# A change to a kernel

A Trainium2 kernel in Tile for eight cores. Each change is traced through the code before it is run; then its result is given, and at the end why.

## The reference

~~~python
import numpy as np
import jax
import jax.numpy as jnp
def _softmax(x, axis=-1):
    return jax.nn.softmax(x, axis=axis)
def _gelu(x):
    return jax.nn.gelu(x, approximate=True)
def _silu(x):
    return jax.nn.silu(x)
def _sigmoid(x):
    return jax.nn.sigmoid(x)
def _layernorm(x, axis=-1, eps=1e-05):
    m = jnp.mean(x, axis=axis, keepdims=True)
    v = jnp.var(x, axis=axis, keepdims=True)
    return (x - m) / jnp.sqrt(v + eps)
def _scatter_add(tgt, idx, src, axis=0):
    return tgt.at[idx].add(src)
def _segment_sum(src, seg, n):
    return jax.ops.segment_sum(src, seg, n)
kernel_name = 'mk_xattn_ffn_d1_seqx_r4_3efd0d'
def setup_float32(seed: int=0):
    np.random.seed(seed)
    _w = jnp.asarray
    def _rec_inputs():
        import jax
        import jax.numpy as jnp
        _rk = jax.random.key(0)
        x = -0.0002928 + 1 * jax.random.normal(jax.random.fold_in(_rk, 1), (8, 256, 256), jnp.float32)
        _lenS = 256 - jax.random.randint(jax.random.fold_in(_rk, 7), (8,), 0, max(1, 256 // 4) + 1, jnp.int32)
        _lenS2 = 120 - jax.random.randint(jax.random.fold_in(_rk, 8), (8,), 0, max(1, 120 // 4) + 1, jnp.int32)
        _ctx_1024P = jax.random.normal(jax.random.fold_in(_rk, 11), (8, 16, 256), jnp.float32)
        _ctx_1024c = jax.random.dirichlet(jax.random.fold_in(_rk, 511), 0.3 * jnp.ones((16,), jnp.float32), (8, 120))
        _ctx_1024t = jnp.einsum('bsk,bkd->bsd', _ctx_1024c, _ctx_1024P)
        _ctx_1024t = _ctx_1024t * jax.lax.rsqrt(jnp.mean(jnp.square(_ctx_1024t)) + 1e-12) * 0.953939
        ctx_1024 = -1.39393e-06 + 0.999914 * (_ctx_1024t + 0.3 * jax.random.normal(jax.random.fold_in(_rk, 611), (8, 120, 256), jnp.float32))
        return (x, ctx_1024)
    x, ctx_1024 = _rec_inputs()
    def _L0_xattn_setup():
        import jax, jax.numpy as jnp
        import numpy as np
        H = 16
        D = 64
        key = jax.random.key(0)
        ks = jax.random.split(key, 11)
        b, n, dm = (2, 512, 256)
        s = 1.0 / np.sqrt(dm)
        return {'q': jax.random.normal(ks[0], (b, n, dm), jnp.float32), 'k': jax.random.normal(ks[1], (b, n, dm), jnp.float32), 'v': jax.random.normal(ks[2], (b, n, dm), jnp.float32), 'Wq': jax.random.normal(ks[3], (dm, H * D), jnp.float32) * s, 'bq': jax.random.normal(ks[4], (H * D,), jnp.float32) * 0.01, 'Wk': jax.random.normal(ks[5], (dm, H * D), jnp.float32) * s, 'bk': jax.random.normal(ks[6], (H * D,), jnp.float32) * 0.01, 'Wv': jax.random.normal(ks[7], (dm, H * D), jnp.float32) * s, 'bv': jax.random.normal(ks[8], (H * D,), jnp.float32) * 0.01, 'Wo': jax.random.normal(ks[9], (H * D, dm), jnp.float32) * s, 'bo': jax.random.normal(ks[10], (dm,), jnp.float32) * 0.01}
    _L0_xattn_all = _L0_xattn_setup()
    _L0_xattn_in = {k: v for k, v in _L0_xattn_all.items() if k in ('Wq', 'bq', 'Wk', 'bk', 'Wv', 'bv', 'Wo', 'bo')}
    del _L0_xattn_all
    def _L0_ffn_setup():
        import jax, jax.numpy as jnp
        import numpy as np
        QMAX = 127.0
        def _ste_round(v):
            return v + jax.lax.stop_gradient(jnp.round(v) - v)
        def _act_fake_quant(x, clip_factor):
            scale = jax.nn.sigmoid(clip_factor) * jnp.max(jnp.abs(x)) / QMAX
            return jnp.clip(_ste_round(x / scale), -QMAX - 1.0, QMAX) * scale
        def _weight_fake_quant(w):
            scale = jnp.max(jnp.abs(w), axis=1, keepdims=True) / QMAX
            return jnp.clip(_ste_round(w / scale), -QMAX - 1.0, QMAX) * scale
        key = jax.random.key(0)
        k1, k2, k3, k4 = jax.random.split(key, 4)
        B, S, H, I = (8, 2048, 256, 704)
        return {'x': jax.random.normal(k1, (B, S, H), dtype=jnp.float32), 'clip_x': jnp.full((1,), 4.0, dtype=jnp.float32), 'clip_down': jnp.full((1,), 4.0, dtype=jnp.float32), 'w_gate': jax.random.normal(k2, (I, H), dtype=jnp.float32) * 0.02, 'w_up': jax.random.normal(k3, (I, H), dtype=jnp.float32) * 0.02, 'w_down': jax.random.normal(k4, (H, I), dtype=jnp.float32) * 0.02}
    _L0_ffn_all = _L0_ffn_setup()
    _L0_ffn_in = {k: v for k, v in _L0_ffn_all.items() if k in ('clip_x', 'clip_down', 'w_gate', 'w_up', 'w_down')}
    del _L0_ffn_all
    return {'x': x, 'ctx_1024': ctx_1024, 'L0_xattn_Wq': _L0_xattn_in['Wq'], 'L0_xattn_bq': _L0_xattn_in['bq'], 'L0_xattn_Wk': _L0_xattn_in['Wk'], 'L0_xattn_bk': _L0_xattn_in['bk'], 'L0_xattn_Wv': _L0_xattn_in['Wv'], 'L0_xattn_bv': _L0_xattn_in['bv'], 'L0_xattn_Wo': _L0_xattn_in['Wo'], 'L0_xattn_bo': _L0_xattn_in['bo'], 'L0_ffn_clip_x': _L0_ffn_in['clip_x'], 'L0_ffn_clip_down': _L0_ffn_in['clip_down'], 'L0_ffn_w_gate': _L0_ffn_in['w_gate'], 'L0_ffn_w_up': _L0_ffn_in['w_up'], 'L0_ffn_w_down': _L0_ffn_in['w_down']}
def reference_float32(x, ctx_1024, L0_xattn_Wq, L0_xattn_bq, L0_xattn_Wk, L0_xattn_bk, L0_xattn_Wv, L0_xattn_bv, L0_xattn_Wo, L0_xattn_bo, L0_ffn_clip_x, L0_ffn_clip_down, L0_ffn_w_gate, L0_ffn_w_up, L0_ffn_w_down):
    import jax
    import jax.numpy as jnp
    def _L0_xattn_ref(q, k, v, Wq, bq, Wk, bk, Wv, bv, Wo, bo):
        import jax, jax.numpy as jnp
        import numpy as np
        H = 16
        D = 64
        b, n_q, _ = q.shape
        n_k = k.shape[1]
        qh = (q @ Wq + bq).reshape(b, n_q, H, D)
        kh = (k @ Wk + bk).reshape(b, n_k, H, D)
        vh = (v @ Wv + bv).reshape(b, n_k, H, D)
        scores = jnp.einsum('bnhd,bmhd->bhnm', qh, kh)
        causal = jnp.triu(jnp.ones((n_q, n_k), dtype=bool), k=1)
        scores = jnp.where(causal, -jnp.inf, scores)
        att = jax.nn.softmax(scores / np.sqrt(D).astype(np.float32), axis=-1)
        att_out = jnp.einsum('bhnm,bmhd->bnhd', att, vh).reshape(b, n_q, H * D)
        return att_out @ Wo + bo
    def _L0_ffn_ref(x, clip_x, clip_down, w_gate, w_up, w_down):
        import jax, jax.numpy as jnp
        import numpy as np
        QMAX = 127.0
        def _ste_round(v):
            return v + jax.lax.stop_gradient(jnp.round(v) - v)
        def _act_fake_quant(x, clip_factor):
            scale = jax.nn.sigmoid(clip_factor) * jnp.max(jnp.abs(x)) / QMAX
            return jnp.clip(_ste_round(x / scale), -QMAX - 1.0, QMAX) * scale
        def _weight_fake_quant(w):
            scale = jnp.max(jnp.abs(w), axis=1, keepdims=True) / QMAX
            return jnp.clip(_ste_round(w / scale), -QMAX - 1.0, QMAX) * scale
        xq = _act_fake_quant(x, clip_x[0])
        gate = jnp.einsum('bsh,ih->bsi', xq, _weight_fake_quant(w_gate))
        up = jnp.einsum('bsh,ih->bsi', xq, _weight_fake_quant(w_up))
        h = _act_fake_quant(jax.nn.silu(gate) * up, clip_down[0])
        return jnp.einsum('bsi,hi->bsh', h, _weight_fake_quant(w_down))
    x = x + _L0_xattn_ref(_layernorm(x, axis=-1), ctx_1024, ctx_1024, L0_xattn_Wq, L0_xattn_bq, L0_xattn_Wk, L0_xattn_bk, L0_xattn_Wv, L0_xattn_bv, L0_xattn_Wo, L0_xattn_bo)
    x = x + _L0_ffn_ref(_layernorm(x, axis=-1), L0_ffn_clip_x, L0_ffn_clip_down, L0_ffn_w_gate, L0_ffn_w_up, L0_ffn_w_down)
    return x
_drawn_inputs = setup_float32
def setup_float32(seed=0):
    import zlib
    import numpy as np
    out = dict(_drawn_inputs(seed))
    spreads = {}
    factors = {'L0_xattn_bq': 8.0,
     'L0_xattn_bk': 8.0,
     'L0_xattn_bv': 4.433,
     'L0_xattn_bo': 8.0,
     'L0_ffn_w_gate': 2.881,
     'L0_ffn_w_up': 2.764,
     'L0_ffn_w_down': 2.705}
    for name, (base, spread) in spreads.items():
        noise = np.random.default_rng([zlib.crc32(name.encode()), seed]).standard_normal(out[name].shape)
        drawn = base * np.exp(spread * noise) if base else spread * noise
        out[name] = jnp.asarray(drawn.astype(out[name].dtype))
    for name, factor in factors.items():
        out[name] = (out[name] * factor).astype(out[name].dtype)
    return out
def setup_inputs():
    return {k: jnp.asarray(v).astype(jnp.bfloat16) for k, v in setup_float32(0).items()}
def reference(**inputs):
    out = reference_float32(**{k: v.astype(jnp.float32) for k, v in inputs.items()})
    return jax.tree.map(lambda v: v.astype(jnp.bfloat16), out)
~~~

## The kernel

This version passes the check below.

~~~python
from concourse import bass, mybir
from concourse.replica_groups import get_cc_xor_peer_info
F32 = mybir.dt.float32
BF16 = mybir.dt.bfloat16
FP16 = mybir.dt.float16
ALU = mybir.AluOpType
ACTF = mybir.ActivationFunctionType
AX = mybir.AxisListType
ENG = mybir.EngineType
ALL = ("core_a", "core_b", "hbm")
NEG = -1.0e30
MAGIC = 12582912.0
PIPE = {ENG.PE, ENG.DVE, ENG.Activation, ENG.Pool}
HMAGIC = 1536.0
NQ, NK, DM, NH, HD, NI = 256, 120, 256, 16, 64, 704
NT = 6
GU = 2 * 2 * 88
PAY = GU + NT * 32
ORDER = """
xtr K1 xcp K0 kc1:ACT Q0 kc0:DVE K2 wre wsc wcl Q1 qc0:ACT S10 kc2:ACT S00 qc1:ACT Q2 qc2:ACT M10 M00 S11 D10
S01 M11 T10 M01 S02 E00 D11 S12 C10 M02 V0 E01 M12 E02 D12 Q3 T01 vc0:DVE W1 wc1:DVE qc3:ACT T00 C00:DVE W0
C01:ACT wc0:ACT T11 C11 S03 cx A0 M03 E03 V1 N0 T02 C02:DVE S13 M13 vc1:ACT A1 T03 T12 N1 C12 B0 bc0:DVE B1 A2
C03:ACT D13 A30 N30 bc1:ACT T13 C13 O0 N2 A31 B2 N31 O1 B30 bc30:DVE bc2:ACT B31 bc31:ACT O2 O31 O30
""".split()
def input_shard_spec():
    return {
        "x": (ALL, None, None),
        "ctx_1024": (ALL, None, None),
        "L0_ffn_w_gate": (ALL, None),
        "L0_ffn_w_up": (ALL, None),
        "L0_ffn_w_down": (ALL, None),
    }
def kernel(tc, ins, outs):
    nc = tc.nc
    V, S, G, T = nc.vector, nc.scalar, nc.gpsimd, nc.tensor
    out = outs[0]
    with (
        tc.sbuf_pool(name="sb", bufs=1) as sb,
        tc.sbuf_pool(name="wk", bufs=2) as wk,
        tc.psum_pool(name="ps", bufs=6) as ps,
        tc.psum_pool(name="ps1", bufs=1) as ps1,
    ):
        gath = [sb.tile([128, 8, DM], BF16, name=f"gath{qt}") for qt in range(2)]
        every = sb.tile([128, 8, PAY], FP16, name="every")
        mx1 = sb.tile([1, 8, 1], F32, name="mx1")
        mx2 = sb.tile([1, 8, 1], F32, name="mx2")
        with tc.collective(
            replica_groups=[list(range(8))],
            shared_outs=[gath[0][:], gath[1][:], every[:], mx1[:], mx2[:]],
            sems=5,
        ) as cc:
            body(tc, nc, V, S, G, T, ins, out, sb, wk, ps, ps1, cc, gath, every, mx1, mx2)
def body(tc, nc, V, S, G, T, ins, out, sb, wk, ps, ps1, cc, gath, every, mx1, mx2):
    s_w, s_1, s_2, *s_o = cc.sems
    x = sb.tile([128, 2, DM], BF16, name="x")
    ctx = sb.tile([NK, DM], BF16, name="ctx")
    wq = sb.tile([128, 2, 1024], BF16, name="wq")
    wkk = sb.tile([128, 2, 1024], BF16, name="wkk")
    wv = sb.tile([128, 2, 1024], BF16, name="wv")
    wo = sb.tile([128, 8, DM], BF16, name="wo")
    wgu = sb.tile([88, 2, DM], BF16, name="wgu")
    wd = sb.tile([32, NI], BF16, name="wd")
    bq = sb.tile([1, 1024], BF16, name="bq")
    bv = sb.tile([1, 1024], BF16, name="bv")
    bo = sb.tile([1, DM], BF16, name="bo")
    clip = sb.tile([1, 2], BF16, name="clip")
    def wld(eng, t, src, c0, c1):
        eng.dma_start(
            out=t[:, :, c0:c1],
            in_=src.rearrange("(k p) n -> p k n", p=128)[:, :, c0:c1],
        )
    def row(eng, dst, src):
        eng.dma_start(out=dst, in_=src.rearrange("(a n) -> a n", a=1))
    nc.sync.dma_start(out=x[:], in_=ins["x"][0].rearrange("(t p) d -> p t d", p=128))
    nc.scalar.dma_start(out=ctx[:], in_=ins["ctx_1024"][0])
    nc.sync.dma_start(out=wgu[:, 0, :], in_=ins["L0_ffn_w_gate"][:, :])
    nc.sync.dma_start(out=wgu[:, 1, :], in_=ins["L0_ffn_w_up"][:, :])
    nc.sync.dma_start(out=wd[:], in_=ins["L0_ffn_w_down"][:, :])
    wld(nc.sync, wq, ins["L0_xattn_Wq"], 0, 512)
    wld(nc.scalar, wkk, ins["L0_xattn_Wk"], 0, 512)
    row(nc.sync, bq[:], ins["L0_xattn_bq"])
    wld(nc.scalar, wkk, ins["L0_xattn_Wk"], 512, 1024)
    wld(nc.sync, wq, ins["L0_xattn_Wq"], 512, 1024)
    row(nc.sync, bv[:], ins["L0_xattn_bv"])
    wld(nc.sync, wv, ins["L0_xattn_Wv"], 0, 1024)
    nc.sync.dma_start(out=wo[:], in_=ins["L0_xattn_Wo"].rearrange("(t p) n -> p t n", p=128))
    row(nc.sync, bo[:], ins["L0_xattn_bo"])
    row(nc.sync, clip[:, 0:1], ins["L0_ffn_clip_x"])
    row(nc.sync, clip[:, 1:2], ins["L0_ffn_clip_down"])
    ident = sb.tile([128, 128], BF16, name="ident")
    identf = sb.tile([128, 128], F32, name="identf")
    identh = sb.tile([128, 128], FP16, name="identh")
    mask1 = sb.tile([128, NK], BF16, name="mask1")
    kbd = sb.tile([128, 8, 2, NK], FP16, name="kbd")
    vv = sb.tile([NK, NH, HD + 1], FP16, name="vv")
    onesb = sb.tile([1, 256], BF16, name="onesb")
    eps = sb.tile([128, 1], F32, name="eps")
    hmag = sb.tile([128, 1], F32, name="hmag")
    half = sb.tile([128, 2], F32, name="half")
    nmag = sb.tile([128, 128], FP16, name="nmag")
    warm = sb.tile([128, 512], BF16, name="warm")
    crow = sb.tile([1, 2, 128], F32, name="crow")
    wgt = sb.tile([128, 4, 768], FP16, name="wgt")
    h = sb.tile([128, NT, NQ], FP16, name="h")
    am2 = sb.tile([128, 4], F32, name="am2")
    qd = sb.tile([32, NT * 128], FP16, name="wdq")
    ctxT = sb.tile([128, 2, NK], BF16, name="ctxT")
    xT = sb.tile([128, 2, NQ], FP16, name="xT")
    qT = sb.tile([128, 8, NQ], FP16, name="qT")
    attT = sb.tile([128, 8, NQ], FP16, name="attT")
    with tc.manual_schedule(engines=PIPE):
        V.memset(warm[:], 0.0)
        V.memset(onesb[:], 1.0)
        V.memset(crow[:], 1.0)
        V.memset(vv[:, :, HD : HD + 1], 1.0)
        V.memset(am2[:], 0.0)
        V.memset(hmag[:], HMAGIC)
        V.memset(eps[:], 1e-5)
        V.memset(nmag[:], -HMAGIC)
        G.memset(ident[:], 1.0)
        G.affine_select(ident[:], ident[:], [[-1, 128]], ALU.is_equal, 0.0, base=0, channel_multiplier=1)
        G.memset(half[:], -0.5)
        V.tensor_copy(identh[:], ident[:])
        V.memset(kbd[0:64, :, 1, :], 0.0)
        V.memset(kbd[64:128, :, 0, :], 0.0)
        V.tensor_copy(identf[:], ident[:])
        G.memset(mask1[:], 0.0)
        G.affine_select(mask1[:], mask1[:], [[-1, NK]], ALU.is_ge, NEG, base=0, channel_multiplier=1)
        G.memset(qd[:, 704:768], 0.0)
        V.memset(wgt[:, :, 704:768], 0.0)
        S.preload_act_table(ACTF.Sqrt)
        def keep_warm(n, tag, cols=512):
            p = ps.tile([128, 512], F32, name="pw", tag=tag)
            for i in range(n):
                T.matmul(p[:, 0:cols], warm[:, 0:128], warm[:, 0:cols], start=True, stop=True)
        keep_warm(8, "u")
        def stats(mv, st, xs):
            for t in range(2):
                V.bn_stats(st[:, t, :], xs[t])
            for t in range(2):
                V.bn_aggr(mv[:, t, :], st[:, t, :])
        def rstd(rs, mv, ve):
            G.tensor_scalar(ve[:], mv[:, :, 1], 1e-5, 1.0, ALU.add, ALU.mult)
            G.tensor_tensor(rs[:], ve[:], half[:], ALU.pow)
        st1 = sb.tile([128, 2, 6], F32, name="st1")
        mv1 = sb.tile([128, 2, 2], F32, name="mv1")
        rs1 = sb.tile([128, 2], F32, name="rs1")
        ve1 = sb.tile([128, 2], F32, name="ve1")
        xn = sb.tile([128, 2, DM], FP16, name="xn")
        stats(mv1, st1, [x[:, 0, :], x[:, 1, :]])
        S.activation(ve1[:], mv1[:, :, 1], ACTF.Sqrt, bias=eps[:])
        S.preload_act_table(ACTF.Exp)
        V.reciprocal(rs1[:], ve1[:])
        wsc = {}
        def wstep(src, parts, groups, nm):
            am = sb.tile([parts, groups], F32, name=nm + "am")
            V.tensor_reduce(am[:], src, AX.X, ALU.max, apply_absolute_value=True)
            wsc[nm] = am
        def wstep2(parts, groups, nm):
            am = wsc[nm]
            sc = sb.tile([parts, groups], F32, name=nm + "sc")
            V.tensor_scalar(sc[:], am[:], 1.0 / 127.0, None, ALU.mult)
            iv = sb.tile([parts, groups], F32, name=nm + "iv")
            V.reciprocal(iv[:], sc[:])
            wsc[nm] = sc, iv
        guq = sb.tile([88, 2, DM], FP16, name="guq")
        gut = sb.tile([88, 2, DM], FP16, name="gut")
        wdt = sb.tile([32, NI], FP16, name="wdt")
        def wround():
            iv = wsc["gu"][1]
            for g in range(2):
                G.tensor_scalar(gut[:, g, :], wgu[:, g, :], iv[:, g : g + 1], HMAGIC, ALU.mult, ALU.add)
            G.tensor_scalar(wdt[:], wd[:], wsc["wd"][1][:], HMAGIC, ALU.mult, ALU.add)
        p = ps.tile([128, 2, 128], BF16, name="p", tag="u")
        for k in range(2):
            T.transpose(p[:, k, 0:NK], ctx[:, k * 128 : (k + 1) * 128], ident[0:NK, 0:NK])
        V.tensor_copy(ctxT[:], p[:, :, 0:NK])
        for t in range(2):
            V.tensor_scalar(xn[:, t, :], x[:, t, :], mv1[:, t, 0:1], rs1[:, t : t + 1], ALU.subtract, ALU.mult)
        wstep(wgu[:], 88, 2, "gu")
        wstep2(88, 2, "gu")
        cex = sb.tile([1, 2], F32, name="cex")
        def bank(shape, dt):
            return ps.tile(shape, dt, name="p", tag="u")
        U = {}
        def xtr():
            U["x"] = bank([128, 2, 256], FP16)
            for t in range(2):
                for k in range(2):
                    T.transpose(U["x"][:, k, t * 128 : (t + 1) * 128], xn[:, t, k * 128 : (k + 1) * 128], identh[:])
        def xcp():
            V.tensor_copy(xT[:], U["x"][:])
        def kproj(g):
            n = 4 if g == 2 else 2
            U["K", g] = p = bank([128, n, NK], F32)
            for j in range(n):
                t = 2 * g + j
                for k in range(2):
                    T.matmul(p[:, j, :], wkk[:, k, t * 128 : (t + 1) * 128], ctxT[:, k, :], start=(k == 0), stop=(k == 1))
        def kcopy(g, copy):
            for par in range(2):
                r = slice(64 * par, 64 * par + 64)
                copy(kbd[r, 2 * g : (8 if g == 2 else 2 * g + 2), par, :], U["K", g][r])
        Q = {}
        def qproj(i):
            Q[i] = p = bank([128, 2, NQ], F32)
            for j in range(2):
                c = slice((2 * i + j) * 128, (2 * i + j + 1) * 128)
                T.matmul(p[:, j, :], bq[:, c], onesb[:], start=True, stop=False)
                for k in range(2):
                    T.matmul(p[:, j, :], wq[:, k, c], xT[:, k, :], start=False, stop=(k == 1))
        def qcopy(i, eng):
            if eng is S:
                S.activation(qT[:, 2 * i : 2 * i + 2, :], Q[i][:], ACTF.Copy, scale=0.125)
            else:
                V.tensor_scalar(qT[:, 2 * i : 2 * i + 2, :], Q[i][:], 0.125, None, ALU.mult)
        def vproj(g):
            U["V", g] = p = bank([NK, 512], F32)
            T.matmul(p[:], onesb[:, 0:NK], bv[:, g * 512 : (g + 1) * 512], start=True, stop=False)
            for k in range(2):
                T.matmul(p[:], ctxT[:, k, :], wv[:, k, g * 512 : (g + 1) * 512], start=False, stop=(k == 1))
        def vcopy(g, copy):
            copy(vv[:, 8 * g : 8 * g + 8, 0:HD], U["V", g][:].rearrange("p (h d) -> p h d", d=HD))
        ST, NM, P, TP, pT, PV, an, AT = {}, {}, {}, {}, {}, {}, {}, {}
        for g in range(4):
            NM[g] = sb.tile([128, 2, 4], F32, name=f"negm{g}")
            pT[g] = wk.tile([NK, 4, NQ], FP16, name="pT")
            an[g] = wk.tile([128, 2, 4, HD], FP16, name="an")
        def scores(qt, g):
            ST[qt, g] = p = bank([128, 4, NK], F32)
            if qt == 0:
                T.matmul(p[:], ident[:], mask1[:].unsqueeze(1).broadcast_to([128, 4, NK]), start=True, stop=False)
            for j in range(2):
                T.matmul(p[:, 2 * j : 2 * j + 2, :], qT[:, 2 * g + j, qt * 128 : (qt + 1) * 128],
                         kbd[:, 2 * g + j, :, :], start=(qt == 1), stop=(qt == 1 or j == 1))
        def rowmax(qt, g):
            V.tensor_reduce(NM[g][:, qt, :], ST[qt, g][:], AX.X, ALU.max, negate=True)
        def shift(qt, g):
            P[qt, g] = wk.tile([128, 4, NK], FP16, name=f"P{qt}")
            V.tensor_tensor(P[qt, g][:], ST[qt, g][:], NM[g][:, qt, :].unsqueeze(2).broadcast_to([128, 4, NK]), ALU.add)
        def shift_exp(qt, g):
            P[qt, g] = wk.tile([128, 4, NK], FP16, name=f"P{qt}")
            for j in range(4):
                S.activation(P[qt, g][:, j, :], ST[qt, g][:, j, :], ACTF.Exp, bias=NM[g][:, qt, j : j + 1])
        def trans(qt, g):
            TP[qt, g] = p = bank([NK, 4, 128], FP16)
            for j in range(4):
                T.transpose(p[:, j, :], P[qt, g][:, j, :], identh[:])
        def tcopy(qt, g, copy):
            copy(pT[g][:, :, qt * 128 : (qt + 1) * 128], TP[qt, g][:])
        def texp(qt, g):
            S.activation(pT[g][:, :, qt * 128 : (qt + 1) * 128], TP[qt, g][:], ACTF.Exp)
        def attend(g, qts):
            if len(qts) == 2:
                PV[g] = ps1.tile([128, 2, 512], F32, name="pav")[:, :, 0:260]
            else:
                PV[g, qts[0]] = bank([128, 1, 260], F32)[:]
            for a, qt in enumerate(qts):
                p = PV[g] if len(qts) == 2 else PV[g, qt]
                for j in range(4):
                    T.matmul(p[:, a, j * 65 : j * 65 + 65], pT[g][:, j, qt * 128 : (qt + 1) * 128],
                             vv[:, 4 * g + j, :], start=True, stop=True)
        def norm(g, qts):
            n = len(qts)
            p = (PV[g] if n == 2 else PV[g, qts[0]]).rearrange("p a (h d) -> p a h d", d=65)
            rc = wk.tile([128, n, 4, 1], F32, name=f"rc{n}")
            V.reciprocal(rc[:], p[:, :, :, 64:65])
            V.tensor_tensor(an[g][:, qts[0] : qts[0] + n], p[:, :, :, 0:64], rc[:].broadcast_to([128, n, 4, HD]), ALU.mult)
        def atrans(g, qts):
            av = an[g][:].rearrange("p a h d -> p a (h d)")
            AT[g, qts[0]] = p = bank([128, 2, len(qts) * 128], FP16)
            for a, qt in enumerate(qts):
                for t in range(2):
                    T.transpose(p[:, t, a * 128 : (a + 1) * 128], av[:, qt, t * 128 : (t + 1) * 128], identh[:])
        def acopy(g, qts, copy):
            copy(attT[:, 2 * g : 2 * g + 2, qts[0] * 128 : (qts[-1] + 1) * 128], AT[g, qts[0]][:])
        py = []
        def oproj(g, qts):
            if g == 0:
                for qt in range(2):
                    py.append(bank([128, DM], F32))
                    T.matmul(py[qt][:], ident[:], x[:, qt, :], start=True, stop=False)
                    T.matmul(py[qt][:], onesb[:, 0:128], bo[:], start=False, stop=False)
            for qt in qts:
                for t in range(2 * g, 2 * g + 2):
                    T.matmul(py[qt][:], attT[:, t, qt * 128 : (qt + 1) * 128], wo[:, t, :], start=False, stop=(t == 7))
        def wclamp():
            V.tensor_scalar(gut[:], gut[:], HMAGIC + 127.0, HMAGIC - 128.0, ALU.min, ALU.max)
            V.tensor_scalar(wdt[:], wdt[:], HMAGIC + 127.0, HMAGIC - 128.0, ALU.min, ALU.max)
        def wscale():
            sc = wsc["gu"][0]
            for g in range(2):
                G.tensor_scalar(guq[:, g, :], gut[:, g, :], -HMAGIC, sc[:, g : g + 1], ALU.add, ALU.mult)
            sc = wsc["wd"][0]
            tv = wdt[:].rearrange("p (r i) -> p r i", i=88)
            G.tensor_scalar(
                qd[:, 0:640].rearrange("p (t r j) -> p t r j", r=8, j=16),
                tv[:, :, 0:80].rearrange("p r (t j) -> p t r j", j=16),
                -HMAGIC, sc[:, 0:1], ALU.add, ALU.mult,
            )
            G.tensor_scalar(
                qd[:, 640:704].rearrange("p (r j) -> p r j", j=8), tv[:, :, 80:88],
                -HMAGIC, sc[:, 0:1], ALU.add, ALU.mult,
            )
        pay = sb.tile([128, PAY], FP16, name="pay")
        def wtrans(i):
            if i == 0:
                U["W", 0] = p = bank([128, 4, 88], FP16)
                for k in range(2):
                    for g in range(2):
                        T.transpose(p[:, 2 * k + g, :], guq[:, g, k * 128 : (k + 1) * 128], identh[0:88, 0:88])
            else:
                U["W", 1] = p = bank([128, NT, 32], FP16)
                for t in range(NT):
                    T.transpose(p[:, t, :], qd[:, t * 128 : (t + 1) * 128], identh[0:32, 0:32])
        sent = []
        def wcopy(i, copy):
            c = pay[:, GU:PAY] if i else pay[:, 0:GU]
            copy(c.rearrange("p (a b) -> p a b", b=32 if i else 88), U["W", i][:])
            sent.append(i)
            if len(sent) == 2:
                inc = cc.remote_dma_broadcast_einops(every[:], pay[:], remote_sem=s_w, repeat="R p f -> S p R f")
                cc.wait_inc(s_w, inc, acquire=[every[:]])
        def crows():
            S.activation(cex[:], clip[:], ACTF.Exp, scale=-1.0)
            V.tensor_scalar(cex[:], cex[:], 1.0, 127.0, ALU.add, ALU.mult)
            V.reciprocal(cex[:], cex[:])
            for j in range(2):
                V.tensor_scalar(crow[:, j, :], crow[:, j, :], cex[:, j : j + 1], None, ALU.mult)
        def regroup():
            for a in range(4):
                src = every[:, :, 88 * a : 88 * a + 88]
                G.tensor_copy(wgt[:, a, 0:640].rearrange("p (t r j) -> p t r j", r=8, j=16),
                              src[:, :, 0:80].rearrange("p r (t j) -> p t r j", j=16))
                G.tensor_copy(wgt[:, a, 640:704].rearrange("p (r j) -> p r j", j=8), src[:, :, 80:88])
        B = (0, 1)
        by_exp = {w[1:] for w in ORDER if w[0] == "E"}
        for word in ORDER:
            name, _, e = word.partition(":")
            copy = S.copy if e == "ACT" else V.tensor_copy
            kind, n = name.rstrip("0123456789"), [int(c) for c in name if c.isdigit()]
            if kind == "xtr":
                xtr()
            elif kind == "xcp":
                xcp()
            elif kind == "wre":
                wstep(wd[:].rearrange("p (a n) -> p a n", a=1), 32, 1, "wd")
            elif kind == "wsc":
                wstep2(32, 1, "wd")
                wround()
            elif kind == "K":
                kproj(n[0])
            elif kind == "kc":
                kcopy(n[0], copy)
            elif kind == "Q":
                qproj(n[0])
            elif kind == "qc":
                qcopy(n[0], S if e == "ACT" else V)
            elif kind == "V":
                vproj(n[0])
            elif kind == "vc":
                vcopy(n[0], copy)
            elif kind == "S":
                scores(*n)
            elif kind == "M":
                rowmax(*n)
            elif kind == "D":
                shift(*n)
            elif kind == "E":
                shift_exp(*n)
            elif kind == "T":
                trans(*n)
            elif kind == "C":
                if name[1:] in by_exp:
                    tcopy(*n, copy)
                else:
                    texp(*n)
            elif kind in ("A", "N", "B", "bc", "O"):
                qts = n[1:] or B
                if kind == "A":
                    attend(n[0], qts)
                elif kind == "N":
                    norm(n[0], qts)
                elif kind == "B":
                    atrans(n[0], qts)
                elif kind == "bc":
                    acopy(n[0], qts, copy)
                else:
                    oproj(n[0], qts)
            elif kind == "wcl":
                wclamp()
                wscale()
            elif kind == "W":
                wtrans(n[0])
            elif kind == "wc":
                wcopy(n[0], copy)
            elif kind == "cx":
                crows()
        regroup()
        S.preload_act_table(ACTF.Silu)
        st2 = sb.tile([128, 2, 6], F32, name="st2")
        mv2 = sb.tile([128, 2, 2], F32, name="mv2")
        rs2 = sb.tile([128, 2], F32, name="rs2")
        ve2 = sb.tile([128, 2], F32, name="ve2")
        yc = sb.tile([128, 2, DM], F32, name="yc")
        xn2 = sb.tile([128, 2, DM], F32, name="xn2")
        x2 = sb.tile([128, 2, DM], F32, name="x2")
        ay = sb.tile([128, 2], F32, name="ay")
        am1 = sb.tile([128, 1], F32, name="am1")
        stats(mv2, st2, [py[0][:], py[1][:]])
        rstd(rs2, mv2, ve2)
        nm2 = sb.tile([128, 1], F32, name="nm2")
        V.tensor_scalar(nm2[:], mv2[:, 1, 0:1], -1.0, None, ALU.mult)
        S.activation(yc[:, 1, :], py[1][:], ACTF.Identity, bias=nm2[:])
        V.tensor_scalar(yc[:, 0, :], py[0][:], mv2[:, 0, 0:1], None, ALU.subtract)
        for t in range(2):
            V.tensor_reduce(ay[:, t : t + 1], yc[:, t, :], AX.X, ALU.max, apply_absolute_value=True)
        V.tensor_tensor(ay[:], ay[:], rs2[:], ALU.mult)
        V.tensor_tensor(am1[:], ay[:, 0:1], ay[:, 1:2], ALU.max)
        def send_max(col, mx, sem, nm, tag):
            p = ps.tile([1, 128], F32, name="p", tag=tag)
            T.transpose(p[:], col, identf[:])
            am = sb.tile([1, 1], F32, name=nm + "am")
            V.tensor_reduce(am[:], p[:], AX.X, ALU.max)
            inc = cc.remote_dma_broadcast_einops(mx[:], am[:], remote_sem=sem, repeat="R p f -> S p R f")
            cc.wait_inc(sem, inc, acquire=[mx[:]])
        def global_scale(mx, j, nm):
            p = ps.tile([128, 8], F32, name="p", tag="u")
            T.matmul(p[:], crow[:, j, :], mx[:].rearrange("p r f -> p (r f)"), start=True, stop=True)
            s = sb.tile([128, 1], F32, name=nm + "s")
            V.tensor_reduce(s[:], p[:], AX.X, ALU.max)
            iv = sb.tile([128, 1], F32, name=nm + "iv")
            V.reciprocal(iv[:], s[:])
            return s, iv
        px = [ps.tile([128, NQ], F32, name="p", tag="u") for k in range(2)]
        send_max(am1[:], mx1, s_1, "q1", "u")
        for t in range(2):
            S.activation(xn2[:, t, :], yc[:, t, :], ACTF.Copy, scale=rs2[:, t : t + 1])
            for k in range(2):
                T.transpose(px[k][:, t * 128 : (t + 1) * 128], xn2[:, t, k * 128 : (k + 1) * 128], identf[:])
        for t in range(2):
            S.copy(x2[:, t, :], py[t][:])
        keep_warm(3, "u", 256)
        sx, ivx = global_scale(mx1, 0, "q1")
        keep_warm(7, "u", 256)
        xq = sb.tile([128, 2, NQ], BF16, name="xq")
        xqt = sb.tile([128, 2, NQ], FP16, name="xqt")
        S.activation(xqt[:, 1, :], px[1][:], ACTF.Identity, scale=ivx[:], bias=hmag[:])
        V.tensor_scalar(xqt[:, 0, :], px[0][:], ivx[:], HMAGIC, ALU.mult, ALU.add)
        for k in range(2):
            V.tensor_scalar(xqt[:, k, :], xqt[:, k, :], HMAGIC + 127.0, HMAGIC - 128.0, ALU.min, ALU.max)
        for k in range(2):
            V.tensor_scalar(xq[:, k, :], xqt[:, k, :], HMAGIC, None, ALU.subtract)
        def wcols(k, gu, t):
            return wgt[:, 2 * k + gu, 128 * t : 128 * t + 128]
        chunks = ((0, 1), (2, 3), (4,), (5,))
        for i, ts in enumerate(chunks):
            w = len(ts)
            pg = bank([128, w, NQ], F32)
            pu = bank([128, w, NQ], F32)
            for gu, pp in ((0, pg), (1, pu)):
                for j, t in enumerate(ts):
                    for k in range(2):
                        T.matmul(pp[:, j, :], wcols(k, gu, t), xq[:, k, :], start=(k == 0), stop=(k == 1))
            sil = wk.tile([128, 2, NQ], FP16, name="sil")[:, 0:w, :]
            S.activation(sil, pg[:], ACTF.Silu, scale=sx[:])
            hh = h[:, ts[0] : ts[0] + w, :]
            if i == 1:
                up = wk.tile([128, 2, NQ], FP16, name="up")
                S.activation(up[:], pu[:], ACTF.Copy, scale=sx[:])
                V.tensor_tensor(hh, up[:], sil, ALU.mult)
            else:
                V.scalar_tensor_tensor(hh, pu[:], sx[:], sil, ALU.mult, ALU.mult)
            V.tensor_reduce(am2[:, i : i + 1], hh.rearrange("p a b -> p (a b)"), AX.X, ALU.max,
                            apply_absolute_value=True)
        keep_warm(8, "u", 256)
        amx = sb.tile([128, 1], F32, name="amx")
        V.tensor_reduce(amx[:], am2[:], AX.X, ALU.max)
        send_max(amx[:], mx2, s_2, "q2", "u")
        wdc = [every[:, :, GU + 32 * t : GU + 32 * t + 32] for t in range(NT)]
        pd = [bank([128, DM], F32) for qt in range(2)]
        pdv = [p[:].rearrange("p (r j) -> p r j", j=32) for p in pd]
        def recenter(ts):
            for t in ts:
                for qt in range(2):
                    T.matmul(pdv[qt], nmag[:], wdc[t], start=(t == 0), stop=False)
        recenter((0, 1, 2))
        sh, ivh = global_scale(mx2, 1, "q2")
        recenter((3, 4, 5))
        keep_warm(3, "u", 256)
        hqt = sb.tile([128, NT, NQ], FP16, name="hqt")
        S.activation(hqt[:, 2:4, :], h[:, 2:4, :], ACTF.Identity, scale=ivh[:], bias=hmag[:])
        S.activation(hqt[:, 4, :], h[:, 4, :], ACTF.Identity, scale=ivh[:], bias=hmag[:])
        G.tensor_scalar(hqt[:, 5, :], h[:, 5, :], ivh[:], HMAGIC, ALU.mult, ALU.add)
        for t in (0, 1):
            V.tensor_scalar(hqt[:, t, :], h[:, t, :], ivh[:], HMAGIC, ALU.mult, ALU.add)
        for c in (slice(0, 1), slice(1, 2), slice(2, 4), slice(5, 6), slice(4, 5)):
            V.tensor_scalar(hqt[:, c, :], hqt[:, c, :], HMAGIC + 127.0, HMAGIC - 128.0, ALU.min, ALU.max)
        fin = sb.tile([128, 2, DM], BF16, name="fin")
        for ts in ((0, 1, 2, 3), (5, 4)):
            for qt in range(2):
                for t in ts:
                    T.matmul(pdv[qt], hqt[:, t, qt * 128 : (qt + 1) * 128], wdc[t],
                             start=False, stop=(t == 4))
        for qt in range(2):
            V.scalar_tensor_tensor(fin[:, qt, :], pd[qt][:], sh[:], x2[:, qt, :], ALU.mult, ALU.add)
    def store(eng, r0, r1, qt, src):
        eng.dma_start(out=out[r0:r1, qt * 128 : (qt + 1) * 128, :].rearrange("r p d -> p r d"), in_=src)
    for arm in tc.SwitchCoreId([ENG.Pool, ENG.SP], n=128):
        rank = arm.logical % 8
        if rank == 0:
            n = 0
            for r in range(1, 8):
                n += get_cc_xor_peer_info(arm.logical ^ r, r, node_id_4=arm.node_id_4).peer_dma_mask.bit_count()
            for qt in range(2):
                store(nc.sync, 0, 1, qt, fin[:, qt : qt + 1, :])
            for qt in range(2):
                cc.wait_inc(s_o[qt], n, acquire=[gath[qt][:]])
                store(nc.sync, 1, 8, qt, gath[qt][:, 1:8, :])
        else:
            peer = get_cc_xor_peer_info(arm.logical, rank, node_id_4=arm.node_id_4)
            for qt in range(2):
                cc.remote_dma(gath[qt][:, rank, :], fin[:, qt, :], remote_sem=s_o[qt], pid=peer.peer_pid,
                              routing_id=peer.peer_routing_id, dma_engine_mask=peer.peer_dma_mask)
~~~

## The check

Each version is built for the chip and then run in the instruction-level simulator with its race detector on. The run must end, and the outputs must be finite and agree with the reference within bounds. A version can fail by a data race, a semaphore race, a deadlock, NaN or inf, wrong values, a read of memory that it has not written, or a refusal by the build. The simulator fills memory that was never written with NaN and refuses most reads of bytes that still belong to an earlier tile. Tile gives a tile its slot at its first write; tiles of one tag take their slots in the order in which the code first writes them, while other ready work may be reordered; a deadlock over slots is found when the kernel is built. The race detector takes semaphore waits and drains, with what follows from them, as order. Queue order serves between TensorE's matmuls and transposes, except in the row-tile case below; on another engine it does not order a compute instruction's write after an earlier compute instruction's read, whatever the distance. It also counts as data races, when nothing orders them, two engines on one PSUM bank and 32-partition quadrant, reads included; two matmuls from different row tiles of one tiling mode into one bank and quadrant; and two Pool instructions in which different Q7 cores both read or both write the same 16 partitions, the cores being counted from each operand's start partition. A wait on an engine's compute instruction covers its earlier compute instructions. Most reads of SBUF or PSUM bytes last written under another tensor's name are refused, padding included.

## Change 1, to the kernel above

~~~diff
--- before.py
+++ after.py
@@ -17,10 +17,10 @@
 GU = 2 * 2 * 88
 PAY = GU + NT * 32
 ORDER = """
-xtr K1 xcp K0 kc1:ACT Q0 kc0:DVE K2 wre wsc wcl Q1 qc0:ACT S10 kc2:ACT S00 qc1:ACT Q2 qc2:ACT M10 M00 S11 D10
-S01 M11 T10 M01 S02 E00 D11 S12 C10 M02 V0 E01 M12 E02 D12 Q3 T01 vc0:DVE W1 wc1:DVE qc3:ACT T00 C00:DVE W0
-C01:ACT wc0:ACT T11 C11 S03 cx A0 M03 E03 V1 N0 T02 C02:DVE S13 M13 vc1:ACT A1 T03 T12 N1 C12 B0 bc0:DVE B1 A2
-C03:ACT D13 A30 N30 bc1:ACT T13 C13 O0 N2 A31 B2 N31 O1 B30 bc30:DVE bc2:ACT B31 bc31:ACT O2 O31 O30
+K1 wre xtr K0 kc1:ACT xcp wsc kc0:ACT Q0 Q2 qc0:ACT wcl S10 qc2:ACT K2 M10 S00 D10 kc2:ACT Q1 M00 W1 S12 D00
+T10 qc1:ACT wc1:DVE W0 M12 T00 C10 D12 S01 wc0:ACT C00 S11 M01 T12 M11 S02 C12 D01 V0 M02 T01 vc0:ACT D11 Q3
+C01 A0 D02 qc3:ACT T11 cx S13 C11 N0 S03 M13 T02 A1 C02 M03 B0 D13 bc0:ACT V1 T13 vc1:ACT N1 B1 C13 D03 A2
+bc1:DVE T03 A31 N2 C03 O0 N31 A30 B2 N30 B31 bc2:ACT O1 bc31:DVE B30 O2 bc30:DVE O30 O31
 """.split()
 def input_shard_spec():
     return {
~~~

### Trace

1. The diff has one hunk, the `ORDER` string. It reorders the calls touching PSUM tag "u" (6 banks), `pav`, the `wk` tags `pT`, `an`, `P0`, `P1` (2 slots each), `pay`, `kbd`, `vv` and `qT`. `E00 E01 E02 E03` disappear; `D00 D01 D02 D03` appear. W1/wc1 now precede W0/wc0. Several copies change engine.

2. Is every word present once, after its producers? S, M, D, T and C each hold all eight (qt, g) pairs. kc0, qc0 precede S10; kc2, qc2 precede S12; kc1, qc1 precede S01 and S11; Q3, qc3 precede S13. V0, vc0 precede A0; vc1 precedes A2. Each g runs A, N, B, bc, O in that order, and `py` is made by O0, the first O. `wre`, `wsc`, `wcl` precede W1. This closes: every value is produced earlier in program order.

3. Does the payload still go out whole? `sent.append(i)` gives [1] at wc1 and [1, 0] at wc0; the broadcast follows at length 2. wc1 fills columns 352:544 and wc0 0:352, on 128 partitions. `qd[:, 704:768]` was cleared by Pool earlier. `s_w` keeps its single increment and wait.

4. Do the six "u" banks run out? First trips: K1, x, K0 make 3 live; kc1, xcp, kc0 empty them. Middle: at S12 S00, Q1, W1, S12 are 4; at T00 S12, T10, W0, T00 are 4; at S02 S01, S11, T12, S02 are 4; at T01 S11, S02, V0, T01 are 4. Last: py0, py1, A30, B2 are 4, and later py0, py1, B31 are 3 after bc2. The peak of 4 leaves banks spare.

5. Which `pT` tiles hold the two slots? First writes: C10 gives g0, C12 gives g2, C01 gives g1. At C01 both slots are held, and g0 is freed only by A0, the next word. Is this a cycle? C01 is on ScalarE and A0 on TensorE. A0 needs C10, C00 and vc0:ACT, all before C01 on ScalarE; T01 and Q3 ahead of it on TensorE do not need C01. TensorE can run A0 and free g0. g3 at C13 takes g1's slot after A1. There is no dependency cycle, though a scheduler holding one total order over engines would stick here; the printed lines name only `engines=PIPE`.

6. Do `P` and `an` fit? D00/T00, D01/T01, D02/T02 and D03/T03 alternate, as do the P1 ones. `an` goes g0, g1, g2, g3; B0 precedes N2 and B1 precedes N31. Both fit.

7. What changes when E goes? `by_exp = {w[1:] for w in ORDER if w[0] == "E"}` becomes empty, so every C word calls `texp`, ignoring its suffix. Exp is applied once per element, after the transpose. Algebraically this equals the old path.

8. Does the intermediate fit its dtype? Earlier, qt = 0 went through `shift_exp`: the fp32 PSUM score minus the row maximum entered Exp directly, so masked elements became 0 before the fp16 write. Qt = 1 used `shift`, and `scores` adds the mask only under `if qt == 0`.

9. Now D00 runs `V.tensor_tensor(P[qt, g][:], ST[qt, g][:], NM...)` on masked scores. For row 0, columns 1 to 119 hold about -1.0e30; row 127 has none, since key ≤ 119 is allowed. The row maximum is an ordinary score, so the sum stays about -1e30. `P` is declared `FP16`, whose largest finite magnitude is 65504. The conversion gives -inf for 119 columns of row 0, 118 of row 1, and so on.

10. Would -inf remain harmless? Exp of -inf is 0 per the Trainium skill's ScalarE page. Before that comes `T.transpose` against `identh`, which the TensorE page describes as `in.T @ identity`; as a product, -inf times 0 is NaN and would spread across queries. A pure move would still leave an infinity on the way. The skill does not say whether the fp16 conversion saturates; a clamp at -65504 would give 0 after Exp.

11. Weighing: the infinity at D00, in all four qt = 0 groups, occurs on every schedule if fp16 overflow gives -inf. The `pT` slot inversion is only a possible fault and has a path out. The forecast is a non-finite value, first in `P0` at D00.

Verdict before the run: it produces NaN or inf (chance of passing: 12 in 100).

### Result

The version produced NaN or inf.

~~~text
concourse.bass_interp.WorkerFailure: Worker process crashed during simulation: 1 (exit code 1), 2 (exit code 1), 3 (exit code 1), 4 (exit code 1), 5 (exit code 1), 6 (exit code 1), 7 (exit code 1), 8 (exit code 1)
Worker 1 raised bass_rust.NonfiniteError: p_342 has 28560 nonfinite elements, 46.484375%
(The other workers' errors are in this exception's `raised`, and on stderr.)
~~~

## Trying a fix

Step 9 found it. `p_342`'s total is 28560 / 0.46484375 = 61440 = 120 × 4 × 128, a `trans` bank; 28560 = 4 × 7140, every masked pair. Step 10's pure move holds. `NEG` must stay finite in fp16, without restoring the removed `E` words.

~~~diff
--- before.py
+++ after.py
@@ -9,5 +9,5 @@
 ENG = mybir.EngineType
 ALL = ("core_a", "core_b", "hbm")
-NEG = -1.0e30
+NEG = -30000.0
 MAGIC = 12582912.0
 PIPE = {ENG.PE, ENG.DVE, ENG.Activation, ENG.Pool}
~~~

A masked shift becomes about -30000 plus ordinary scores, within fp16's 65504, and its Exp is 0; unmasked scores and the row maximum do not change. The edit adds no instruction or tile. The risks are a fault that the crash hid in the new order, such as the third `pT` tile before A0, or a bound missed through fp16 shifts. The build already accepted the slots and qt = 1 already used such shifts, so a pass is expected. Chance of passing: 91 in 100.

The patched version passed the check.

The patch cures the fault: masked shifts stay finite in the FP16 `P` tiles, and the run ended with outputs inside the bounds. It keeps the change's whole order. It relies on scores far smaller than 30000. The pass bears out that A0 after C01 does not deadlock and that fp16 shifts for qt = 0 are precise enough on these inputs. The patched version was not run on a chip.

## Why change 1 failed

The rule that decides the case is the refusal of nonfinite elements, which the message shows, applied to a value written as FP16, which the code declares.

Before the change, `E00` to `E03` kept the infinity out of `P0`: `shift_exp` applied Exp to the fp32 score, so masked entries were 0 before fp16.

On a chip the masked weights would likely end as 0 after `texp` (not run), in which case only the checker objects.

The trace in hindsight. The forecast was right, by the right cause: step 9 decided it, building on steps 7 and 8.

Step 11, "first in `P0` at D00", holds for where an infinity first forms, but the report came later: the message names a `p` tile, filled by the transpose.

Step 1, "W1/wc1 now precede W0/wc0", is false as a change: the first kernel's `ORDER` already has W1 and wc1 before W0 and wc0.

Step 3, "`s_w` keeps its single increment", is right only of the calls: each core makes one broadcast call and one `cc.wait_inc`, which only declares the count, but each of eight senders adds to every receiver's semaphore.

Step 10's two doubts are settled for the simulator. The conversion does not saturate, and the transpose moves infinities without spreading them.

Step 5's `pT` doubt, which rested on an unseen scheduler, is settled by both runs. The failing version was built and reached simulation, and the patched version, with the same order and C01 still before A0, ran to its end.

To carry over. When a reordering moves Exp from before a low-precision tile to after it, check whether a mask constant such as -1.0e30 still fits that tile's dtype, and count the masked elements against the message.
